# A change to a kernel

A Trainium2 kernel in raw Bass. Each change is traced through the code before it is run; then its result is given, and at the end why.

## The inputs

From the reference program:

~~~python
kernel_name = 'mk_lm_tower_d1_tok_ids4096_r4_dd9431'
~~~

The reference program's inputs, by name, type and shape:

~~~text
x: int32 [2, 2048]
L0_tok_W: float32 [1024, 4100]
L0_tok_b: float32 [1024]
L0_attn_w_qkv: float32 [1536, 1024]
L0_attn_b_qkv: float32 [1536]
L0_attn_w_o: float32 [1024, 1024]
L0_attn_b_o: float32 [1024]
L0_ffn_W_base: float32 [1024, 1024]
L0_ffn_b_base: float32 [1024]
L0_ffn_enc0: float32 [32, 1024]
L0_ffn_enc1: float32 [8, 1024]
L0_ffn_coefs0: float32 [3, 1024, 32]
L0_ffn_coefs1: float32 [3, 1024, 8]
L0_ffn_mask0: bool [3, 1024, 32]
L0_ffn_mask1: bool [3, 1024, 8]
~~~

## The kernel

This version passes the check below. Parts that the changes do not touch are left out, as marked.

~~~python
from contextlib import ExitStack
import numpy as np
import concourse.bass as bass
from concourse import mybir
P = 128
F32 = mybir.dt.float32
F32R = mybir.dt.float32r
BF16 = mybir.dt.bfloat16
I32 = mybir.dt.int32
U8 = mybir.dt.uint8
ALU = mybir.AluOpType
ACT = mybir.ActivationFunctionType
AX = mybir.AxisListType.X
BATCH, SEQ, D, VOCAB, ORDER = 2, 2048, 1024, 1024, 4
HEADS, KV_HEADS, HD = 32, 8, 32
GROUP = HEADS // KV_HEADS
Q_DIM, KV_DIM = HEADS * HD, KV_HEADS * HD
QKV_DIM = Q_DIM + 2 * KV_DIM
EPS = 1e-5
R0, R1, E = 32, 8, 3
R = R0 + R1
SCALING = 16.0 / 32.0
DC = D // P
TOKENS = BATCH * SEQ
CT = 512
CHUNKS = TOKENS // CT
TPC = CT // P
QK_TILES = (Q_DIM + KV_DIM) // P
# ... lines 29 to 36 stand in the diff
GROUPS = ALL_HEADS // GROUP
MASKED = -1e30
K_ROWS, M_ROW = 96, 96
class Steps:
    def __init__(self, eng, sem, base):
        self.eng, self.sem, self.at = eng, sem, base
    def do(self, ins):
        self.at = self.at + 1
        ins.then_inc(self.sem, 1)
        self.eng.wait_ge(self.sem, self.at)
def pass_waits(eng, passed):
    eng.sem_inc(passed, 1)
def part_a(nc, x_ctx, tables, tok_b, w_qkv_t, b_qk, b_v, rope, h_dram, q_hi, q_lo, k_hi, k_lo, v_dram, ident_in):
    with ExitStack() as ctx:
        sb = lambda n, s, d: ctx.enter_context(nc.sbuf_tensor(n, s, d))
        sem = lambda n: ctx.enter_context(nc.semaphore(n))
        w_hi = sb("w_hi", [P, DC, QKV_DIM], F32R)
# ... lines 54 to 73 stand in the diff
        std = sb("std", [P, 1], F32)
# ... lines 75 to 81 stand in the diff
        v_ps = ctx.enter_context(nc.psum_tensor("v_ps", [P, 2, 512], F32))
# ... lines 83 to 91 stand in the diff
        qk_ready, qf_done = sem("qk_ready"), sem("qf_done")
        rot_step, rot_done = sem("rot_step"), sem("rot_done")
        rhi_done, rlo_done = sem("rhi_done"), sem("rlo_done")
        rot_stored = [sem(f"rot_stored{s}") for s in range(2)]
# ... lines 96 to 108 stand in the diff
            sp.dma_start(bv[:], b_v.rearrange("(a d) -> a d", a=1).broadcast_to([P, KV_DIM])).then_inc(consts, 16)
            for c in range(DC):
                if c >= W_SLOTS:
                    sp.wait_ge(w_lo_done, c - W_SLOTS + 1)
                sp.dma_start(w_in[c % W_SLOTS], w_qkv_t[c * P:(c + 1) * P, :]).then_inc(w_loaded[c % W_SLOTS], 16)
# ... lines 114 to 184 stand in the diff
            act.wait_ge(consts, 64)
            def deviation(m, t):
                act.wait_ge(var_ready, m * TPC + t + 1)
# ... lines 188 to 237 stand in the diff
                                        ALU.subtract).then_inc(w_lo_done, 1)
            dve.wait_ge(consts, 64)
            LN_STEPS, ROT_STEPS = 4, 3
# ... lines 241 to 247 stand in the diff
                step.do(nc.vector.bn_stats(stats[:, 0, :], h[:, 0:512]))
                step.do(nc.vector.bn_stats(stats[:, 1, :], h[:, 512:1024]))
                pass_waits(dve, dve_passed)
# ... lines 251 to 261 stand in the diff
                sl = slice(t * P, (t + 1) * P)
                nc.vector.tensor_tensor(x_lo[:, :, sl], tr_ps[:, t % 2], x_hi[:, :, sl].bitcast(F32),
                                        ALU.subtract).then_inc(x_lo_done, 1)
            swap = [i ^ 1 for i in range(32)]
            def rotate(n, f):
# ... lines 267 to 273 stand in the diff
                step.do(nc.vector.stream_shuffle(qsw[:, s, :], qf[:, s, :], swap))
                step.do(nc.vector.tensor_tensor(qsw[:, s, :], qsw[:, s, :], tab[:, 1, :], ALU.mult))
                step.do(nc.vector.tensor_tensor(qrot[:, s, :], qf[:, s, :], tab[:, 0, :], ALU.mult))
                nc.vector.tensor_tensor(qrot[:, s, :], qrot[:, s, :], qsw[:, s, :], ALU.add).then_inc(rot_done, 1)
            def rot_low(n, f):
                dve.wait_ge(rhi_done, n * QK_TILES + f + 1)
                nc.vector.tensor_tensor(rot_lo[:, f % 2, :], qrot[:, f % 2, :], rot_hi[:, f % 2, :].bitcast(F32),
# ... lines 281 to 352 stand in the diff
    return [(c, kc, t, h) for c in range(QC) for kc in range(c + 1) for t in range(TPC) for h in range(GROUP)]
QW = CT // 2
QH = SEQ // QW
STEPS, MAXES = score_steps(), max_units()
NS, NM = len(STEPS), len(MAXES)
FIRST_OF = [min(s for s, (c, _) in enumerate(STEPS) if c == k) for k in range(QH)]
LAST_OF = [max(s for s, (c, _) in enumerate(STEPS) if c == k) for k in range(QH)]
LAST_OF_ROWS = [LAST_OF[2 * k + 1] for k in range(QC)]
FIRST_OF_ROWS = [FIRST_OF[2 * k] for k in range(QC)]
K_LAST = [max(s for s, (_, i) in enumerate(STEPS) if i // 2 == k) for k in range(QC)]
K_FIRST = [min(s for s, (_, i) in enumerate(STEPS) if i // 2 == k) for k in range(QC)]
SLOTS, SUM_SLOTS = 8, 4
SCORE_SLOTS, MAX_BANKS = 2, 3
LAG = 3
LEAD, FIRST_LEAD = 18, 12
TURN_AFTER = 5
def max_entries():
    ends = [max(n for n, u in enumerate(MAXES) if u[0] == c) for c in range(QC)]
    entries = []
    for n in range(NM):
        for c in range(QC - 1):
# ... lines 374 to 376 left out
    return entries + [(NS - 1, "turn", QC - 1)]
ENTRIES = max_entries()
NE = len(ENTRIES)
AT_STEP = [[n for n, e in enumerate(ENTRIES) if e[0] == k] for k in range(NS)]
TURN_OF = [[n for n, e in enumerate(ENTRIES) if e[1:] == ("turn", c)][0] for c in range(QC)]
K_MAX_LAST = [max(n for n, e in enumerate(ENTRIES) if e[1] == "max" and MAXES[e[2]][1] == k) for k in range(QC)]
LAST_MAX = [max(n for n, u in enumerate(MAXES) if u[0] == c) for c in range(QC)]
def entries_in(s, first, last):
    lead = lambda k: min(FIRST_LEAD + k + k // 3, k + LEAD) if first else k + LEAD
    return [(k // NS, n) for k in range(lead(s), lead(s + 1)) if k < NS or not last for n in AT_STEP[k % NS]]
def part_b(nc, q_hi, q_lo, k_hi, k_lo, v_dram, o_dram, den_dram, ident_in, mask_qk, mask_kq):
    with ExitStack() as ctx:
        sb = lambda n, s, d: ctx.enter_context(nc.sbuf_tensor(n, s, d))
        sem = lambda n: ctx.enter_context(nc.semaphore(n))
        qs = [sb(f"qs{c}", [P, GROUP, CT], F32R) for c in range(QC)]
        k_max = sb("k_max", [P, SEQ], F32R)
        k_score = sb("k_score", [P, SEQ], F32R)
        vs = sb("vs", [P, QT, HD], F32)
        ones = sb("ones", [P, HD], F32)
# ... lines 396 to 398 left out
        mpart = sb("mpart", [P, GROUP * TPC, QC], F32)
# ... lines 400 to 402 left out
        ident = sb("ident_b", [P, P], F32)
# ... lines 404 to 407 left out
        mx_ps = ctx.enter_context(nc.psum_tensor("mx_ps", [P, MAX_BANKS, CT], F32))
        od_ps = ctx.enter_context(nc.psum_tensor("od_ps", [P, 2, QW], F32))
        q_loaded = [sem(f"q_loaded{c}") for c in range(QC)]
        k_max_loaded = [sem(f"k_max_loaded{c}") for c in range(QC)]
        k_score_loaded = [sem(f"k_score_loaded{c}") for c in range(QC)]
        v_loaded = [sem(f"v_loaded{c}") for c in range(QC)]
# ... lines 414 to 417 left out
        sum_done, batch_done = sem("sum_done"), sem("batch_done")
        od_copied = sem("od_copied")
        stored = [sem(f"stored{s}") for s in range(2)]
        LOAD, STORE = 3 * 16, 2 * 16
        block = ctx.enter_context(nc.Block())
        def groups(group):
            for g in range(GROUPS):
                group(g, g == 0, g == GROUPS - 1)
        @block.sync
        def _(sp):
            def load_q(g, c):
                for r, q in enumerate((q_hi, q_hi, q_lo)):
                    rows = q[g * P:(g + 1) * P, c * CT:(c + 1) * CT]
                    sp.dma_start(qs[c][r * HD:(r + 1) * HD].bitcast(F32), rows.rearrange("(h d) t -> d h t", d=HD)
                                 ).then_inc(q_loaded[c], 16)
            def load_k(dst, g, c, loaded):
                for r, k in enumerate((k_hi, k_lo, k_hi)):
# ... lines 435 to 442 stand in the diff
                             ).then_inc(stored[c % 2], 16)
                sp.dma_start(den_dram[g * GROUP:(g + 1) * GROUP, c * QW:(c + 1) * QW], od_sb[0:P:HD, c % 2, 1, :]
                             ).then_inc(stored[c % 2], 16)
            def send_rows(g, c):
                sp.wait_ge(m_hi_done, g * QC + c + 1)
                for r, m in enumerate((m_hi, m_lo)):
                    if r == 1:
                        sp.wait_ge(max_done, g * NE + TURN_OF[c] + 1)
                    sp.dma_start(qs[c][M_ROW + r:M_ROW + r + 1].bitcast(F32).rearrange("a h (t p) -> a (h t) p", p=P),
                                 m[:].bitcast(F32)).then_inc(m_rows, 16)
            def group(g, first, last):
                def after_scores(s):
                    sp.wait_ge(st_ready, 2 * (g * NS + s + 1))
                def next_q(c):
                    if not last:
                        after_scores(LAST_OF_ROWS[c])
                        load_q(g + 1, c)
                def next_k_max(c):
                    if not last:
                        sp.wait_ge(max_ready, g * NE + K_MAX_LAST[c] + 1)
                        load_k(k_max, g + 1, c, k_max_loaded)
                def next_k_score(c):
                    if not last:
                        after_scores(K_LAST[c])
                        load_k(k_score, g + 1, c, k_score_loaded)
                def next_v(c):
                    if not last:
# ... lines 470 to 472 left out
                if not first:
# ... lines 474 to 487 left out
                if not last:
                    send_rows(g + 1, 0)
                store(g, 5)
                if not last:
# ... lines 492 to 506 left out
            sp.dma_start(ident[:], ident_in).then_inc(consts, 16)
# ... lines 508 to 517 left out
            for s in range(2):
                sp.wait_ge(stored[s], STORE * GROUPS * QH // 2)
        @block.gpsimd
        def _(pool):
            pool.wait_ge(consts, 80)
            nc.gpsimd.tensor_copy(masks[:], consts_in[:]).then_inc(consts_done, 1)
            def pair_sum(g, s):
                c, i = STEPS[s]
                n, lo = g * NS + s, P if i == c else 0
# ... lines 527 to 530 left out
                nc.gpsimd.tensor_tensor(sums[:, n % SUM_SLOTS, :, lo:QW], a, b, ALU.add).then_inc(sum_done, 1)
# ... lines 532 to 535 left out
        def _(act):
            def exps(g, s, half):
                c, i = STEPS[s]
                n, lo = g * NS + s, P if i == c and half == 1 else 0
# ... lines 540 to 542 left out
                nc.scalar.activation(probs[:, n % SLOTS, half, :, lo:QW], st_ps[:, half, :, lo:QW], ACT.Exp,
                                     scale=float(HD) ** -0.5).then_inc(exp_done, 1)
# ... lines 545 to 559 left out
        def _(dve):
            nc.vector.memset(k_score[M_ROW:P, :].bitcast(F32), 1.0).then_inc(ones_done, 1)
            nc.vector.memset(ones[:], 1.0).then_inc(ones_done, 1)
            def row_max(g, n, unit):
# ... lines 564 to 566 left out
                if unit - 1 in LAST_MAX or (unit == 0 and g > 0):
                    dve.wait_ge(max_all, g * QC + c)
# ... lines 569 to 573 left out
            def maxima_rows(g, n, c):
# ... lines 575 to 577 left out
                if g * QC + c > 0:
                    dve.wait_ge(m_rows, 32 * (g * QC + c))
                nc.vector.tensor_scalar(m_hi[:], mt_ps, -1.0, None, ALU.mult).then_inc(m_hi_done, 1)
                dve.wait_ge(m_hi_done, g * QC + c + 1)
                nc.vector.scalar_tensor_tensor(m_lo[:], mt_ps, -1.0, m_hi[:].bitcast(F32),
                                               ALU.mult, ALU.subtract).then_inc(max_done, 1)
# ... lines 584 to 598 left out
        def _(pe):
            pe.wait_ge(consts_done, 1)
            pe.wait_ge(ones_done, 2)
            def row_scores(g, e, unit):
# ... lines 603 to 610 left out
                mm = nc.tensor.matmul(out, qs[c][0:K_ROWS, h, t * P:(t + 1) * P],
                                      k_max[0:K_ROWS, kc * CT:kc * CT + w], start=True, stop=not diagonal)
                if diagonal:
                    mm = nc.tensor.matmul(out[:, w - P:w], ident_m, mqk, start=False, stop=True)
                mm.then_inc(max_ready, 1)
            def turn(g, e, c):
                pe.wait_ge(max_all, g * QC + c + 1)
                nc.tensor.transpose(mx_ps[0:GROUP * TPC, e % MAX_BANKS, 0:P], mcol[:], ident[:]).then_inc(max_ready, 1)
# ... lines 619 to 627 left out
            def scores(g, s, half):
                c, i = STEPS[s]
                n, kt, diagonal = g * NS + s, 2 * i + half, i == c
                lo = P if diagonal and half == 1 else 0
                if s in FIRST_OF_ROWS and half == 0:
                    pe.wait_ge(m_rows, 32 * (g * QC + FIRST_OF_ROWS.index(s) + 1))
# ... lines 634 to 637 left out
                at = c % 2 * QW
                for h in range(0, GROUP, 2):
                    out = st_ps[:, half, h:h + 2, :]
                    mm = nc.tensor.matmul(out[:, :, lo:QW], k_score[0:M_ROW + 2, kt * P:(kt + 1) * P],
                                          qs[c // 2][0:M_ROW + 2, h:h + 2, at + lo:at + QW], start=True,
                                          stop=not diagonal)
                    if diagonal:
                        mm = nc.tensor.matmul(out[:, :, lo:lo + P], ident_m, mkq, start=False, stop=True)
                mm.then_inc(st_ready, 1)
            def values(g, s):
                c, i = STEPS[s]
                n = g * NS + s
                if s in K_FIRST:
                    pe.wait_ge(v_loaded[i // 2], 16 * (g + 1))
                if s in FIRST_OF and g * QH + c > 0:
                    pe.wait_ge(od_copied, g * QH + c)
                for k in range(2):
                    lo = P if i == c and k == 1 else 0
                    for h in range(GROUP):
                        nc.tensor.matmul(od_ps[h * HD:(h + 1) * HD, 0, lo:QW], vs[:, 2 * i + k, :],
                                         probs[:, n % SLOTS, k, h, lo:QW], start=s in FIRST_OF and k == 0, stop=False)
            def denominators(g, s):
                c, i = STEPS[s]
                n, lo = g * NS + s, P if i == c else 0
# ... lines 662 to 666 left out
                for h in range(GROUP):
                    mm = nc.tensor.matmul(od_ps[h * HD:(h + 1) * HD, 1, lo:QW], ones[:],
                                          sums[:, n % SUM_SLOTS, h, lo:QW], start=False, stop=s in LAST_OF)
                mm.then_inc(batch_done, 1)
# ... lines 671 to 689 left out
            for s in range(NS - LAG, NS):
                pe.wait_ge(exp_done, 2 * ((GROUPS - 1) * NS + s + 1))
                batch(GROUPS - 1, s)
def part_c(nc, o_dram, den_dram, recip_dram, h_dram, w_o_t, b_o, w_base_t, b_base, enc, coefs, mask,
           fourier_t, ident_in, out):
    with ExitStack() as ctx:
        sb = lambda n, s, d: ctx.enter_context(nc.sbuf_tensor(n, s, d))
        sem = lambda n: ctx.enter_context(nc.semaphore(n))
        w_hi = sb("wc_hi", [P, 2, DC, D], F32R)
        w_lo = sb("wc_lo", [P, 2, DC, D], F32R)
# ... lines 700 to 703 left out
        xn = sb("xn_c", [P, D], F32)
        a_hi, a_lo = sb("a_hi", [P, DC, P], F32R), sb("a_lo", [P, DC, P], F32R)
        x_hi, x_lo = sb("xc_hi", [P, DC, P], F32R), sb("xc_lo", [P, DC, P], F32R)
        bo, bb = sb("bo", [P, D], F32), sb("bb", [P, D], F32)
        ident = sb("ident_c", [P, P], F32)
        stats, mv = sb("stats_c", [P, 2, 6], F32), sb("mv_c", [P, 2], F32)
        var, std, rstd = sb("var_c", [P, 1], F32), sb("std_c", [P, 1], F32), sb("rstd_c", [P, 1], F32)
# ... lines 711 to 721 left out
        t2_ps = ctx.enter_context(nc.psum_tensor("t2_ps", [P, DC, P], F32))
        o_ps = ctx.enter_context(nc.psum_tensor("oc_ps", [P, D], F32))
# ... lines 724 to 730 left out
        w_hi_done, w_lo_done = sem("wc_hi_done"), sem("wc_lo_done")
# ... lines 732 to 737 left out
        xn_ready, t2_ready = sem("xn_ready_c"), sem("t2_ready")
        x_hi_done, x_lo_done, f_ready = sem("xc_hi_done"), sem("xc_lo_done"), sem("f_ready")
        out_done, dve_passed = sem("out_done"), sem("dve_passed_c")
        out_stored = [sem(f"out_stored{s}") for s in range(2)]
        EMPTY = 16
# ... lines 743 to 755 left out
        def _(sp):
            for e in range(E):
                for dst, src in ((cf, coefs), (mk8[:], mask)):
                    sp.dma_start(dst[:, :, e], src[e].rearrange("(c p) r -> p c r", p=P)).then_inc(coefs_in, 16)
# ... lines 760 to 763 left out
            def load_w(n):
                if n >= 3:
                    sp.wait_ge(w_lo_done, n - 2)
# ... lines 767 to 775 left out
            sp.dma_start(ident[:], ident_in).then_inc(consts, 16)
            for dst, b in ((bo, b_o), (bb, b_base)):
                sp.dma_start(dst[:], b.rearrange("(a d) -> a d", a=1).broadcast_to([P, D])).then_inc(consts, 16)
# ... lines 779 to 784 left out
            def load_h(t, s):
                sp.dma_start(h_in[:, s, :], h_dram[bass.ds(t * P, P), :]).then_inc(h_loaded[s], 16)
            def load_o(t, s):
# ... lines 788 to 790 left out
                by_head = part.rearrange("(c j) t -> j c t", j=P // HD)
# ... lines 792 to 802 left out
            sp.wait_ge(w_lo_done, NW)
            load_h(1, 1)
            def tile(t, s, first, last):
# ... lines 806 to 811 left out
                sp.dma_start(out[bass.ds(t * P, P), :], h1[:, s, :]).then_inc(out_stored[s], 16)
# ... lines 813 to 817 left out
            for s in range(2):
                sp.wait_ge(out_stored[s], EMPTY + 16 * TILES // 2)
        @block.gpsimd
        def _(pool):
            pool.wait_ge(consts, 64)
            def tile(t, s, first, last):
                pool.wait_ge(h_loaded[s], 16 * loads_of(t, s))
                nc.gpsimd.tensor_tensor(h_in[:, s, :], h_in[:, s, :], bo[:], ALU.add).then_inc(hb_done, 1)
                pool.wait_ge(xn_ready, t + 1)
                nc.gpsimd.tensor_tensor(h1[:, s, :], h1[:, s, :], bb[:], ALU.add).then_inc(h1b_done, 1)
            tiles(pool, tile)
        @block.scalar
        def _(act):
            for s in range(2):
                act.sem_inc(out_stored[s], EMPTY)
            for c in range(NW):
# ... lines 834 to 838 left out
                nc.scalar.copy(w_hi[:, l, k, :], w_in[c % 3]).then_inc(w_hi_done, 1)
# ... lines 840 to 844 left out
            def tile(t, s, first, last):
# ... lines 846 to 850 left out
                nc.scalar.copy(x_hi[:], t2_ps[:]).then_inc(x_hi_done, 1)
# ... lines 852 to 854 left out
        def _(dve):
            dve.sem_inc(out_done, ONE)
# ... lines 857 to 864 left out
            def w_low(c):
                dve.wait_ge(w_hi_done, c + 1)
                nc.vector.tensor_tensor(w_lo[:, c // DC, c % DC, :], w_in[c % 3],
                                        w_hi[:, c // DC, c % DC, :].bitcast(F32), ALU.subtract).then_inc(w_lo_done, 1)
# ... lines 869 to 871 left out
            nc.vector.tensor_scalar(tw, o_ps[0:R, :], SCALING, None, ALU.mult).then_inc(tw_done, 1)
            for c in range(DC + 1):
                if c < DC:
# ... lines 875 to 877 left out
                    nc.vector.tensor_tensor(w_in[n % 3], w_in[n % 3], delta_ps[c % 2], ALU.add).then_inc(wsum_done, 1)
# ... lines 879 to 881 left out
            def attended(t, s, first):
# ... lines 883 to 885 left out
                nc.vector.tensor_tensor(a_f[:], o_in[:, s, 0], o_in[:, s, 2], ALU.mult).then_inc(a_ready, 1)
# ... lines 887 to 889 left out
            def finish(t, s):
                dve.wait_ge(f_ready, t + 1)
                dve.wait_ge(h1b_done, t + 1)
                nc.vector.tensor_tensor(h1[:, s, :], f_ps[:], h1[:, s, :], ALU.add).then_inc(out_done, 1)
            def tile(t, s, first, last):
                dve.wait_ge(o_ready, t + 1)
                dve.wait_ge(hb_done, t + 1)
                dve.wait_ge(out_stored[s], EMPTY + 16 * (loads_of(t, s) - 1))
                nc.vector.tensor_tensor(h1[:, s, :], o_ps[:], h_in[:, s, :], ALU.add).then_inc(h1_done, 1)
# ... lines 899 to 902 left out
                pass_waits(dve, dve_passed)
                st.do(nc.vector.bn_aggr(mv[:], stats[:].rearrange("p a s -> p (a s)")))
                nc.vector.tensor_scalar(var[:], mv[:, 1:2], EPS, None, ALU.add).then_inc(var_ready, 1)
# ... lines 906 to 909 left out
                nc.vector.tensor_scalar(xn[:], h1[:, s, :], mv[:, 0:1], rstd[:], ALU.subtract,
                                        ALU.mult).then_inc(xn_ready, 1)
# ... lines 912 to 914 left out
                if not first:
                    finish(t - 1, 1 - s)
                dve.wait_ge(x_hi_done, t + 1)
                nc.vector.tensor_tensor(x_lo[:], t2_ps[:], x_hi[:].bitcast(F32), ALU.subtract).then_inc(x_lo_done, 1)
# ... lines 919 to 921 left out
            finish(TILES - 1, 1)
        @block.tensor
        def _(pe):
            pe.wait_ge(prep, 4)
            for c in range(DC):
                pe.wait_ge(four_in[c % 3], 16 * (c // 3 + 1))
                for n in range(2):
                    mm = nc.tensor.matmul(o_ps[0:R, n * 512:(n + 1) * 512], wr[:, c, :],
                                          four[c % 3][:, n * 512:(n + 1) * 512], start=(c == 0), stop=(c == DC - 1))
                mm.then_inc(tw_ps_done, 1)
            pe.wait_ge(tw_done, 1)
            pe.wait_ge(consts, 64)
            for c in range(DC):
                if c >= 2:
                    pe.wait_ge(wsum_done, c - 1)
                for n in range(2):
                    mm = nc.tensor.matmul(delta_ps[c % 2][:, n * 512:(n + 1) * 512], enc_sb[:, c * P:(c + 1) * P],
                                          tw[:, n * 512:(n + 1) * 512], start=True, stop=True)
                mm.then_inc(delta_ready, 1)
            pe.wait_ge(w_lo_done, NW)
            def turn_x(t, first):
                pe.wait_ge(xn_ready, t + 1)
                if not first:
                    pe.wait_ge(x_lo_done, t)
                for c in range(DC):
                    mm = nc.tensor.transpose(t2_ps[:, c, :], xn[:, c * P:(c + 1) * P], ident[:])
                mm.then_inc(t2_ready, 1)
            def product(out_ps, x, l, done):
                for c in range(DC):
                    for k, (a, b) in enumerate(((0, 0), (0, 1), (1, 0))):
                        for n in range(2):
                            mm = nc.tensor.matmul(out_ps[:, n * 512:(n + 1) * 512], x[a][:, c, :],
                                                  (w_hi, w_lo)[b][:, l, c, n * 512:(n + 1) * 512],
                                                  start=(c == 0 and k == 0), stop=(c == DC - 1 and k == 2))
                mm.then_inc(done, 1)
            def last_layer(t):
                pe.wait_ge(x_lo_done, t + 1)
                pe.wait_ge(out_done, t + ONE)
                product(f_ps, (x_hi, x_lo), 1, f_ready)
            def tile(t, s, first, last):
                pe.wait_ge(a_lo_done, t + 1)
                if not first:
                    pe.wait_ge(h1_done, t)
                product(o_ps, (a_hi, a_lo), 0, o_ready)
                if not first:
                    last_layer(t - 1)
                turn_x(t, first)
            tiles(pe, tile)
            last_layer(TILES - 1)
def build(nc, x_ctx, t0, t1, t2, t3, tok_b, w_qkv_t, b_qk, b_v, w_o_t, b_o, w_base_t, b_base, enc, coefs, mask,
          rope, fourier_t, ident, mask_qk, mask_kq, out):
    scratch = lambda n, s, d: nc.dram_tensor(n, s, d, kind="Internal").ap()
    h_dram = scratch("h_scratch", [TOKENS, D], F32)
    q_hi = scratch("q_hi_scratch", [BATCH * Q_DIM, SEQ], F32)
# ... lines 976 to 982 stand in the diff
    part_a(nc, x_ctx, (t0, t1, t2, t3), tok_b, w_qkv_t, b_qk, b_v, rope, h_dram, q_hi, q_lo, k_hi, k_lo, v_dram, ident)
    part_b(nc, q_hi, q_lo, k_hi, k_lo, v_dram, o_dram, den_dram, ident, mask_qk, mask_kq)
    part_c(nc, o_dram, den_dram, recip_dram, h_dram, w_o_t, b_o, w_base_t, b_base, enc, coefs, mask,
           fourier_t, ident, out)
def rope_table():
    inv = (1.0 / np.float32(10000.0) ** (np.arange(0, HD, 2, dtype=np.float32) / np.float32(HD))).astype(np.float32)
    ang = np.arange(SEQ, dtype=np.float32)[:, None] * inv[None, :]
    cos, sin = np.cos(ang).T, np.sin(ang).T
    cos = np.repeat(cos, 2, axis=0)
    sin = np.stack([-sin, sin], axis=1).reshape(HD, SEQ)
    tab = np.tile(np.stack([cos, sin], axis=1), (P // HD, 1, 1))
    tab = tab.reshape(P, 2, QC, CT).transpose(2, 0, 1, 3)
    return np.ascontiguousarray(np.concatenate([tab] * BATCH)).astype(np.float32)
def fourier_matrix_t():
    n = D
    o = np.arange(n)
# ... lines 999 to 1006 left out
def kernel(**inputs):
# ... lines 1008 to 1011 left out
    ctx = [np.concatenate([np.full((BATCH, s), VOCAB, x.dtype), x[:, :SEQ - s]], axis=1) for s in (3, 2, 1, 0)]
    ctx = np.stack(ctx, axis=-1).reshape(CHUNKS, TPC, P, ORDER).transpose(2, 0, 1, 3).reshape(P, CHUNKS, TPC * ORDER)
    tok = a["L0_tok_W"].T.reshape(ORDER, VOCAB + 1, VOCAB)
    b_qkv = a["L0_attn_b_qkv"]
    order = np.arange(P)
    arrays = {"x_ctx": ctx}
    arrays.update({f"tok_table{k}": tok[k] for k in range(ORDER)})
    arrays.update({
        "tok_b": a["L0_tok_b"],
        "w_qkv_t": a["L0_attn_w_qkv"].T,
        "b_qk": b_qkv[:Q_DIM + KV_DIM].reshape(QK_TILES, P).T,
        "b_v": b_qkv[Q_DIM + KV_DIM:],
# ... lines 1024 to 1027 left out
        "enc": np.concatenate([a["L0_ffn_enc0"], a["L0_ffn_enc1"]], axis=0),
        "coefs": np.concatenate([a["L0_ffn_coefs0"], a["L0_ffn_coefs1"]], axis=2),
        "mask": np.concatenate([a["L0_ffn_mask0"], a["L0_ffn_mask1"]], axis=2),
        "rope": rope_table(),
        "fourier_t": fourier_matrix_t(),
        "ident": np.eye(P, dtype=np.float32),
# ... lines 1034 to 1046 left out
~~~

## The check

Each version is built for the chip and then run in the instruction-level simulator with its race detector on. The run must end, and the outputs must be finite and agree with the reference within bounds. A version can fail by a data race, a semaphore race, a deadlock, NaN or inf, wrong values, a read of memory that it has not written, or a refusal by the build. The simulator fills memory that was never written with NaN and refuses most reads of bytes that still belong to an earlier tile. The race detector takes semaphore waits and drains, with what follows from them, as order. Queue order serves between TensorE's matmuls and transposes, except in the row-tile case below; on another engine it does not order a compute instruction's write after an earlier compute instruction's read, whatever the distance. It also counts as data races, when nothing orders them, two engines on one PSUM bank and 32-partition quadrant, reads included; two matmuls from different row tiles of one tiling mode into one bank and quadrant; and two Pool instructions in which different Q7 cores both read or both write the same 16 partitions, the cores being counted from each operand's start partition. A wait on an engine's compute instruction covers its earlier compute instructions. Most reads of SBUF or PSUM bytes last written under another tensor's name are refused, padding included.

## Change 1, to the kernel above

~~~diff
--- before.py
+++ after.py
@@ -29,8 +29,7 @@
 Q_TILES = Q_DIM // P
 TILES = TOKENS // P
 W_SLOTS = 4
-V_SLOTS = 4
-NORM_BEHIND = (3, 5, 7, 8)
+NORM_AT, TURN_AT = (1, 3, 5, 7), (5, 7)
 QT = SEQ // P
 QC = SEQ // CT
 ALL_HEADS = BATCH * HEADS
@@ -54,20 +53,18 @@
         w_lo = sb("w_lo", [P, DC, QKV_DIM], F32R)
         x_hi = sb("x_hi", [P, DC, CT], F32R)
         x_lo = sb("x_lo", [P, DC, CT], F32R)
-        hbuf = sb("hbuf", [P, TPC, D], F32)
-        xn = sb("xn", [P, TPC, D], F32)
+        hbuf = sb("hbuf", [P, 2, TPC, D], F32)
         tab = sb("tab", [P, 2, CT], F32)
         rotation = sb("rotation", [P, 6, CT], F32)
         qf, qsw, qrot = (rotation[:, 2 * k:2 * k + 2, :] for k in range(3))
         rot_hi = sb("rot_hi", [P, 2, CT], F32R)
         rot_lo = sb("rot_lo", [P, 2, CT], F32R)
-        vt = sb("vt", [P, V_SLOTS, KV_HEADS, HD], F32)
+        vt = sb("vt", [P, TPC, KV_DIM], F32)
         tokb = sb("tokb", [P, D], F32)
         bqk = sb("bqk", [P, QK_TILES], F32)
         bv = sb("bv", [P, KV_DIM], F32)
         ident = sb("ident", [P, P], F32)
-        idx_all = sb("idx_all", [P, CHUNKS, TPC * ORDER], I32)
-        idx = sb("idx", [P, TPC * ORDER], I32)
+        idx = sb("idx_all", [P, CHUNKS, TPC * ORDER], I32)
         stats = sb("stats", [P, 2, 6], F32)
         mv = sb("mv", [P, 2], F32)
         var = sb("var", [P, 1], F32)
@@ -75,7 +72,7 @@
         rstd = sb("rstd", [P, 2], F32)
         shift = sb("shift", [P, 2], F32)
         w_in = [buf[:, s * QKV_DIM:(s + 1) * QKV_DIM]
-                for buf in (xn[:].rearrange("p t d -> p (t d)"), rotation[:].rearrange("p s t -> p (s t)"))
+                for buf in (hbuf[:, 1].rearrange("p t d -> p (t d)"), rotation[:].rearrange("p s t -> p (s t)"))
                 for s in range(W_SLOTS // 2)]
         tr_ps = ctx.enter_context(nc.psum_tensor("tr_ps", [P, 2, DC, P], F32))
         qk_ps = ctx.enter_context(nc.psum_tensor("qk_ps", [P, 2, CT], F32))
@@ -83,9 +80,9 @@
         consts = sem("consts")
         w_loaded = [sem(f"w_loaded{s}") for s in range(W_SLOTS)]
         w_hi_done, w_lo_done = sem("w_hi_done"), sem("w_lo_done")
-        idx_loaded, idx_copied = sem("idx_loaded"), sem("idx_copied")
+        idx_loaded = sem("idx_loaded")
         gathered = [sem(f"gathered{t}") for t in range(TPC)]
-        h_ready, h_stored = sem("h_ready"), sem("h_stored")
+        h_ready, h_stored = sem("h_ready"), [sem(f"h_stored{t}") for t in range(TPC)]
         ln_step, var_ready, std_ready = sem("ln_step"), sem("var_ready"), sem("std_ready")
         norm_ready, xn_ready, tr_ready = sem("norm_ready"), sem("xn_ready"), sem("tr_ready")
         x_hi_done, x_lo_done = sem("x_hi_done"), sem("x_lo_done")
@@ -96,13 +93,12 @@
         tab_loaded = sem("tab_loaded")
         dve_passed, pool_passed = sem("dve_passed"), sem("pool_passed")
         v_ready, v_done = sem("v_ready"), sem("v_done")
-        v_stored = [sem(f"v_stored{s}") for s in range(V_SLOTS)]
-        EMPTY = 16
-        AHEAD = 2
+        v_stored = [sem(f"v_stored{t}") for t in range(TPC)]
         block = ctx.enter_context(nc.Block())
+        LAST = CHUNKS - 1
         @block.sync
         def _(sp):
-            sp.dma_start(idx_all[:], x_ctx).then_inc(idx_loaded, 16)
+            sp.dma_start(idx[:], x_ctx).then_inc(idx_loaded, 16)
             sp.dma_start(ident[:], ident_in).then_inc(consts, 16)
             sp.dma_start(tokb[:], tok_b.rearrange("(a d) -> a d", a=1).broadcast_to([P, D])).then_inc(consts, 16)
             sp.dma_start(bqk[:], b_qk).then_inc(consts, 16)
@@ -114,71 +110,65 @@
             sp.dma_start(tab[:], rope[0]).then_inc(tab_loaded, 16)
             def store_h(m, t):
                 sp.wait_ge(h_ready, m * TPC + t + 1)
-                sp.dma_start(h_dram[bass.ds(m * CT + t * P, P), :], hbuf[:, t, :]).then_inc(h_stored, 16)
+                sp.dma_start(h_dram[m * CT + t * P:m * CT + (t + 1) * P, :], hbuf[:, m % 2, t, :]
+                             ).then_inc(h_stored[t], 16)
             def store_rotated(n, f):
                 sp.wait_ge(rlo_done, n * QK_TILES + f + 1)
-                hi, lo, row = (q_hi, q_lo, f * P) if f < Q_TILES else (k_hi, k_lo, (f - Q_TILES) * P)
-                at = (slice(None), bass.ds((n % QC) * CT, CT))
+                b, cols = n // QC, slice((n % QC) * CT, (n % QC + 1) * CT)
+                hi, lo, row = (q_hi, q_lo, b * Q_DIM + f * P) if f < Q_TILES else \
+                    (k_hi, k_lo, b * KV_DIM + (f - Q_TILES) * P)
                 for dst, src in ((hi, rot_hi), (lo, rot_lo)):
-                    dst_rows = dst[bass.ds((n // QC) * (Q_DIM if f < Q_TILES else KV_DIM) + row, P), :]
-                    sp.dma_start(dst_rows[at], src[:, f % 2, :].bitcast(F32)).then_inc(rot_stored[f % 2], 16)
-            def chunk(n, last):
-                for f in range(QK_TILES):
-                    if not last and f in NORM_BEHIND:
-                        store_h(n + 1, NORM_BEHIND.index(f))
-                    store_rotated(n, f)
-                if not last:
-                    sp.wait_ge(rot_done, (n + 1) * QK_TILES + AHEAD)
-                    sp.dma_start(tab[:], rope[n + 1]).then_inc(tab_loaded, 16)
-                for t in range(TPC):
-                    sp.wait_ge(v_done, n * TPC + t + 1 + AHEAD)
-                    to = v_dram[bass.ds((n // QC) * KV_HEADS, KV_HEADS), :, bass.ds((n % QC) * TPC + t, 1), :]
-                    sp.dma_start(to.rearrange("g p a w -> p g (a w)"),
-                                 vt[:, t, :, :]).then_inc(v_stored[t], 16)
+                    sp.dma_start(dst[row:row + P, cols], src[:, f % 2, :].bitcast(F32)).then_inc(rot_stored[f % 2], 16)
+            def store_v(n, t):
+                sp.wait_ge(v_done, n * TPC + t + 1)
+                sp.dma_start(v_dram[n // QC, :, (n % QC) * TPC + t, :], vt[:, t, :]).then_inc(v_stored[t], 16)
             for t in range(TPC):
                 store_h(0, t)
-            with sp.Fori(0, CHUNKS - 1) as n:
-                chunk(n, False)
-            chunk(CHUNKS - 1, True)
-            sp.wait_ge(h_stored, 16 * TILES)
+            for n in range(CHUNKS):
+                for t in range(2):
+                    store_v(n, t)
+                for f in range(QK_TILES):
+                    if n < LAST and f in NORM_AT:
+                        store_h(n + 1, NORM_AT.index(f))
+                    store_rotated(n, f)
+                if n < LAST:
+                    sp.wait_ge(rot_done, (n + 1) * QK_TILES)
+                    sp.dma_start(tab[:], rope[n + 1]).then_inc(tab_loaded, 16)
+                for t in range(2, TPC):
+                    store_v(n, t)
+            for t in range(TPC):
+                sp.wait_ge(h_stored[t], 16 * CHUNKS)
+                sp.wait_ge(v_stored[t], 16 * CHUNKS)
             for s in range(2):
-                sp.wait_ge(rot_stored[s], EMPTY + 16 * CHUNKS * QK_TILES)
-            for s in range(V_SLOTS):
-                sp.wait_ge(v_stored[s], EMPTY + 16 * CHUNKS * TPC // V_SLOTS)
+                sp.wait_ge(rot_stored[s], 16 * CHUNKS * QK_TILES)
         @block.gpsimd
         def _(pool):
             pool.wait_ge(idx_loaded, 16)
-            def gather(m, first):
-                nc.gpsimd.tensor_copy(idx[:], idx_all[:, m, :] if first else
-                                      idx_all[:, bass.ds(m, 1), :].rearrange("p a k -> p (a k)")
-                                      ).then_inc(idx_copied, 1)
-                pool.wait_ge(idx_copied, m + 1)
-                if not first:
-                    pool.wait_ge(h_stored, 16 * TPC * m)
+            def gather(m, t, k):
+                if k == 0 and m == 1:
+                    pool.wait_ge(tr_ready, t + 1)
+                if k == 0 and m >= 2:
+                    pool.wait_ge(h_stored[t], 16 * (m - 1))
+                    pool.wait_ge(tr_ready, (m - 2) * TPC + t + 1)
+                if k > 0:
+                    pool.wait_ge(gathered[t], 16 * (m * ORDER + k))
+                pass_waits(pool, pool_passed)
+                j = t * ORDER + k
+                nc.gpsimd.indirect_dma_start(
+                    hbuf[:, m % 2, t, :], None, tables[k], bass.IndirectOffsetOnAxis(ap=idx[:, m, j:j + 1], axis=0),
+                    compute_op=ALU.bypass if k == 0 else ALU.add).then_inc(gathered[t], 16)
+            for pair in ((0, 1), (2, 3)):
+                for k in range(ORDER):
+                    for t in pair:
+                        gather(0, t, k)
+            for m in range(1, CHUNKS):
                 for k in range(ORDER):
                     for t in range(TPC):
-                        if k == 0 and not first:
-                            pool.wait_ge(xn_ready, m * TPC - TPC + t + 1)
-                        if k > 0:
-                            pool.wait_ge(gathered[t], 16 * (m * ORDER + k))
-                        pass_waits(pool, pool_passed)
-                        j = t * ORDER + k
-                        nc.gpsimd.indirect_dma_start(
-                            hbuf[:, t, :], None, tables[k],
-                            bass.IndirectOffsetOnAxis(ap=idx[:, j:j + 1], axis=0),
-                            compute_op=ALU.bypass if k == 0 else ALU.add).then_inc(gathered[t], 16)
-                for t in range(TPC):
-                    pool.wait_ge(gathered[t], 16 * (m + 1) * ORDER)
-            gather(0, True)
-            with pool.Fori(1, CHUNKS) as m:
-                gather(m, False)
+                        gather(m, t, k)
+            for t in range(TPC):
+                pool.wait_ge(gathered[t], 16 * CHUNKS * ORDER)
         @block.scalar
         def _(act):
-            act.sem_inc(qf_done, AHEAD)
-            for s in range(2):
-                act.sem_inc(rot_stored[s], EMPTY)
-            for s in range(V_SLOTS):
-                act.sem_inc(v_stored[s], EMPTY)
             for c in range(DC):
                 act.wait_ge(w_loaded[c % W_SLOTS], 16 * (c // W_SLOTS + 1))
                 nc.scalar.copy(w_hi[:, c, :], w_in[c % W_SLOTS]).then_inc(w_hi_done, 1)
@@ -188,50 +178,58 @@
                 nc.scalar.activation(std[:], var[:], ACT.Sqrt).then_inc(std_ready, 1)
             def normalise(m, t):
                 act.wait_ge(norm_ready, m * TPC + t + 1)
-                if not (isinstance(m, int) and m == 0):
-                    act.wait_ge(tr_ready, m * TPC - TPC + t + 1)
-                nc.scalar.activation(xn[:, t, :], hbuf[:, t, :], ACT.Identity, scale=rstd[:, t % 2:t % 2 + 1],
-                                     bias=shift[:, t % 2:t % 2 + 1]).then_inc(xn_ready, 1)
+                if m == 0:
+                    act.wait_ge(w_lo_done, DC)
+                else:
+                    act.wait_ge(h_stored[t], 16 * (m + 1))
+                nc.scalar.activation(hbuf[:, max(m, 1) % 2, t, :], hbuf[:, m % 2, t, :], ACT.Identity,
+                                     scale=rstd[:, t % 2:t % 2 + 1], bias=shift[:, t % 2:t % 2 + 1]
+                                     ).then_inc(xn_ready, 1)
             def x_high(m, t):
-                if not (isinstance(m, int) and m == 0):
-                    act.wait_ge(v_ready, m * TPC - TPC + t + 1)
+                if m > 0 and t < 2:
+                    act.wait_ge(qk_ready, m * QK_TILES)
+                if m > 0 and t >= 2:
+                    act.wait_ge(v_ready, (m - 1) * TPC + t + 1)
                 act.wait_ge(tr_ready, m * TPC + t + 1)
                 nc.scalar.copy(x_hi[:, :, t * P:(t + 1) * P], tr_ps[:, t % 2]).then_inc(x_hi_done, 1)
             def add_bias(n, f):
-                act.wait_ge(qk_ready, n * QK_TILES + f + 1)
-                act.wait_ge(rot_done, n * QK_TILES + f + 1)
+                at = n * QK_TILES + f
+                act.wait_ge(qk_ready, at + 1)
+                if at >= 2:
+                    act.wait_ge(rot_done, at - 1)
                 nc.scalar.activation(qf[:, f % 2, :], qk_ps[:, f % 2, :], ACT.Identity,
                                      bias=bqk[:, f:f + 1]).then_inc(qf_done, 1)
             def rot_high(n, f):
-                act.wait_ge(rot_done, n * QK_TILES + f + 1 + AHEAD)
-                act.wait_ge(rot_stored[f % 2], EMPTY + 32 * (n * (QK_TILES // 2) + f // 2))
+                at = n * QK_TILES + f
+                act.wait_ge(rot_done, at + 1)
+                if at >= 2:
+                    act.wait_ge(rot_stored[f % 2], 32 * (at // 2))
                 nc.scalar.copy(rot_hi[:, f % 2, :], qrot[:, f % 2, :]).then_inc(rhi_done, 1)
-            def chunk(n, last):
+            for t in range(0, TPC, 2):
+                for k in range(2):
+                    deviation(0, t + k)
+                    normalise(0, t + k)
+                for k in range(2):
+                    x_high(0, t + k)
+            for n in range(CHUNKS):
                 for f in range(QK_TILES):
+                    if f == QK_TILES - 1 and n < LAST:
+                        x_high(n + 1, 0)
+                        x_high(n + 1, 1)
                     add_bias(n, f)
                     if f >= 1:
                         rot_high(n, f - 1)
-                    if not last and f - 1 in NORM_BEHIND:
-                        normalise(n + 1, NORM_BEHIND.index(f - 1))
-                    if not last and f in NORM_BEHIND:
-                        deviation(n + 1, NORM_BEHIND.index(f))
-                for t in range(TPC):
-                    if not last:
-                        x_high(n + 1, t)
-                    if t == 0:
-                        rot_high(n, QK_TILES - 1)
-            for t in range(TPC):
-                deviation(0, t)
-                normalise(0, t)
-            for t in range(TPC):
-                x_high(0, t)
-            with act.Fori(0, CHUNKS - 1) as n:
-                chunk(n, False)
-            chunk(CHUNKS - 1, True)
+                    if n < LAST and f - 1 in NORM_AT:
+                        normalise(n + 1, NORM_AT.index(f - 1))
+                    if n < LAST and f in NORM_AT:
+                        deviation(n + 1, NORM_AT.index(f))
+                if n < LAST:
+                    x_high(n + 1, 2)
+                rot_high(n, QK_TILES - 1)
+                if n < LAST:
+                    x_high(n + 1, 3)
         @block.vector
         def _(dve):
-            dve.sem_inc(rot_done, AHEAD)
-            dve.sem_inc(v_done, AHEAD)
             for c in range(DC):
                 dve.wait_ge(w_hi_done, c + 1)
                 nc.vector.tensor_tensor(w_lo[:, c, :], w_in[c % W_SLOTS], w_hi[:, c, :].bitcast(F32),
@@ -241,7 +239,7 @@
             def layer_norm(m, t):
                 at = m * TPC + t
                 step = Steps(dve, ln_step, at * LN_STEPS)
-                h = hbuf[:, t, :]
+                h = hbuf[:, m % 2, t, :]
                 dve.wait_ge(gathered[t], 16 * ORDER * (m + 1))
                 nc.vector.tensor_tensor(h, h, tokb[:], ALU.add).then_inc(h_ready, 1)
                 dve.wait_ge(h_ready, at + 1)
@@ -251,11 +249,11 @@
                 step.do(nc.vector.bn_aggr(mv[:], stats[:].rearrange("p a s -> p (a s)")))
                 nc.vector.tensor_scalar(var[:], mv[:, 1:2], EPS, None, ALU.add).then_inc(var_ready, 1)
                 dve.wait_ge(std_ready, at + 1)
-                if not (isinstance(m, int) and m == 0 and t < 2):
+                if at >= 2:
                     dve.wait_ge(xn_ready, at - 1)
                 step.do(nc.vector.reciprocal(rstd[:, t % 2:t % 2 + 1], std[:]))
                 nc.vector.tensor_scalar(shift[:, t % 2:t % 2 + 1], mv[:, 0:1], rstd[:, t % 2:t % 2 + 1], -1.0,
-                                               ALU.mult, ALU.mult).then_inc(norm_ready, 1)
+                                        ALU.mult, ALU.mult).then_inc(norm_ready, 1)
                 dve.wait_ge(norm_ready, at + 1)
             def x_low(m, t):
                 dve.wait_ge(x_hi_done, m * TPC + t + 1)
@@ -267,7 +265,7 @@
                 at = n * QK_TILES + f
                 step = Steps(dve, rot_step, at * ROT_STEPS)
                 s = f % 2
-                dve.wait_ge(qf_done, at + 1 + AHEAD)
+                dve.wait_ge(qf_done, at + 1)
                 if f == 0:
                     dve.wait_ge(tab_loaded, 16 * (n + 1))
                 pass_waits(dve, dve_passed)
@@ -281,72 +279,89 @@
                                         ALU.subtract).then_inc(rlo_done, 1)
             def values(n, t):
                 dve.wait_ge(v_ready, n * TPC + t + 1)
-                dve.wait_ge(v_stored[t], EMPTY + 16 * n)
-                by_head = lambda a: a.rearrange("p (h w) -> p h w", w=HD)
-                nc.vector.tensor_tensor(vt[:, t], by_head(v_ps[:, t % 2, 0:KV_DIM]), by_head(bv[:]), ALU.add
-                                        ).then_inc(v_done, 1)
-            def chunk(n, last):
+                if n > 0:
+                    dve.wait_ge(v_stored[t], 16 * n)
+                nc.vector.tensor_tensor(vt[:, t], v_ps[:, t % 2, 0:KV_DIM], bv[:], ALU.add).then_inc(v_done, 1)
+            for t in range(0, TPC, 2):
+                layer_norm(0, t)
+                layer_norm(0, t + 1)
+                x_low(0, t)
+                x_low(0, t + 1)
+            for n in range(CHUNKS):
+                values(n, 0)
+                values(n, 1)
                 for f in range(QK_TILES):
+                    if f == QK_TILES - 1 and n < LAST:
+                        x_low(n + 1, 0)
+                        x_low(n + 1, 1)
                     rotate(n, f)
                     if f >= 1:
                         rot_low(n, f - 1)
-                    if f in NORM_BEHIND and not last:
-                        layer_norm(n + 1, NORM_BEHIND.index(f))
-                for t in range(TPC):
-                    values(n, t)
-                    if not last:
-                        x_low(n + 1, t)
-                    if t == 0:
-                        rot_low(n, QK_TILES - 1)
-            for t in range(TPC):
-                layer_norm(0, t)
-            for t in range(TPC):
-                x_low(0, t)
-            with dve.Fori(0, CHUNKS - 1) as n:
-                chunk(n, False)
-            chunk(CHUNKS - 1, True)
+                    if n < LAST and f in NORM_AT:
+                        layer_norm(n + 1, NORM_AT.index(f))
+                values(n, 2)
+                if n < LAST:
+                    x_low(n + 1, 2)
+                rot_low(n, QK_TILES - 1)
+                values(n, 3)
+                if n < LAST:
+                    x_low(n + 1, 3)
         @block.tensor
         def _(pe):
             pe.wait_ge(consts, 64)
-            pe.wait_ge(w_lo_done, DC)
             def transpose(m, t):
                 at = m * TPC + t
                 pe.wait_ge(xn_ready, at + 1)
-                if not (isinstance(m, int) and m == 0 and t < 2):
+                if at >= 2:
                     pe.wait_ge(x_lo_done, at - 1)
                 for c in range(DC):
-                    mm = nc.tensor.transpose(tr_ps[:, t % 2, c, :], xn[:, t, c * P:(c + 1) * P], ident[:])
+                    mm = nc.tensor.transpose(tr_ps[:, t % 2, c, :], hbuf[:, max(m, 1) % 2, t, c * P:(c + 1) * P],
+                                             ident[:])
                 mm.then_inc(tr_ready, 1)
-            def chunk(n, last):
-                pe.wait_ge(x_lo_done, (n + 1) * TPC)
+            def queries_keys(n, f):
+                at = n * QK_TILES + f
+                if f == 0:
+                    pe.wait_ge(x_lo_done, (n + 1) * TPC)
+                if at >= 2:
+                    pe.wait_ge(qf_done, at - 1)
+                for c in range(DC):
+                    w = (w_hi[:, c, f * P:(f + 1) * P], w_lo[:, c, f * P:(f + 1) * P])
+                    x = (x_hi[:, c, :], x_lo[:, c, :])
+                    for k, (a, b) in enumerate(((0, 0), (0, 1), (1, 0))):
+                        mm = nc.tensor.matmul(qk_ps[:, f % 2, :], w[a], x[b], start=(c == 0 and k == 0),
+                                              stop=(c == DC - 1 and k == 2))
+                mm.then_inc(qk_ready, 1)
+            def values(n, t):
+                at = n * TPC + t
+                pe.wait_ge(x_lo_done, at + 1)
+                if at >= 2:
+                    pe.wait_ge(v_done, at - 1)
+                for c in range(DC):
+                    w = (w_hi[:, c, Q_DIM + KV_DIM:], w_lo[:, c, Q_DIM + KV_DIM:])
+                    x = (x_hi[:, c, t * P:(t + 1) * P], x_lo[:, c, t * P:(t + 1) * P])
+                    for k, (a, b) in enumerate(((0, 0), (1, 0), (0, 1))):
+                        mm = nc.tensor.matmul(v_ps[:, t % 2, 0:KV_DIM], x[b], w[a], start=(c == 0 and k == 0),
+                                              stop=(c == DC - 1 and k == 2))
+                mm.then_inc(v_ready, 1)
+            transpose(0, 0)
+            transpose(0, 1)
+            pe.wait_ge(w_lo_done, DC)
+            values(0, 0)
+            values(0, 1)
+            transpose(0, 2)
+            transpose(0, 3)
+            for n in range(CHUNKS):
+                if n > 0:
+                    values(n, 0)
+                    values(n, 1)
                 for f in range(QK_TILES):
-                    pe.wait_ge(qf_done, n * QK_TILES + f + 1)
-                    for c in range(DC):
-                        w = (w_hi[:, c, f * P:(f + 1) * P], w_lo[:, c, f * P:(f + 1) * P])
-                        x = (x_hi[:, c, :], x_lo[:, c, :])
-                        for k, (a, b) in enumerate(((0, 0), (0, 1), (1, 0))):
-                            mm = nc.tensor.matmul(qk_ps[:, f % 2, :], w[a], x[b], start=(c == 0 and k == 0),
-                                                  stop=(c == DC - 1 and k == 2))
-                    mm.then_inc(qk_ready, 1)
-                if not last:
-                    transpose(n + 1, 0)
-                    transpose(n + 1, 1)
-                for t in range(TPC):
-                    pe.wait_ge(v_done, n * TPC + t + 1)
-                    for c in range(DC):
-                        w = (w_hi[:, c, Q_DIM + KV_DIM:], w_lo[:, c, Q_DIM + KV_DIM:])
-                        x = (x_hi[:, c, t * P:(t + 1) * P], x_lo[:, c, t * P:(t + 1) * P])
-                        for k, (a, b) in enumerate(((0, 0), (1, 0), (0, 1))):
-                            mm = nc.tensor.matmul(v_ps[:, t % 2, 0:KV_DIM], x[b], w[a], start=(c == 0 and k == 0),
-                                                  stop=(c == DC - 1 and k == 2))
-                    mm.then_inc(v_ready, 1)
-                    if not last and 0 < t < TPC - 1:
-                        transpose(n + 1, t + 1)
-            for t in range(TPC):
-                transpose(0, t)
-            with pe.Fori(0, CHUNKS - 1) as n:
-                chunk(n, False)
-            chunk(CHUNKS - 1, True)
+                    queries_keys(n, f)
+                    if n < LAST and f in TURN_AT:
+                        transpose(n + 1, TURN_AT.index(f))
+                for t in range(2, TPC):
+                    values(n, t)
+                    if n < LAST:
+                        transpose(n + 1, t)
 def score_steps():
     return [(c, i) for c in range(QH) for i in [c] + list(range(c))]
 def max_units():
@@ -435,8 +450,9 @@
                     sp.dma_start(dst[r * HD:(r + 1) * HD, c * CT:(c + 1) * CT].bitcast(F32),
                                  k[g * HD:(g + 1) * HD, c * CT:(c + 1) * CT]).then_inc(loaded[c], 16)
             def load_v(g, c):
-                sp.dma_start(vs[:, c * TPC:(c + 1) * TPC, :], v_dram[g, :, c * TPC:(c + 1) * TPC, :]
-                             ).then_inc(v_loaded[c], 16)
+                b, h = g // KV_HEADS, g % KV_HEADS
+                sp.dma_start(vs[:, c * TPC:(c + 1) * TPC, :],
+                             v_dram[b, :, c * TPC:(c + 1) * TPC, h * HD:(h + 1) * HD]).then_inc(v_loaded[c], 16)
             def store(g, c):
                 sp.wait_ge(od_copied, g * QH + c + 1)
                 sp.dma_start(o_dram[g * P:(g + 1) * P, c * QW:(c + 1) * QW], od_sb[:, c % 2, 0, :]
@@ -976,7 +992,7 @@
     q_lo = scratch("q_lo_scratch", [BATCH * Q_DIM, SEQ], F32)
     k_hi = scratch("k_hi_scratch", [BATCH * KV_DIM, SEQ], F32)
     k_lo = scratch("k_lo_scratch", [BATCH * KV_DIM, SEQ], F32)
-    v_dram = scratch("v_scratch", [GROUPS, P, QT, HD], F32)
+    v_dram = scratch("v_scratch", [BATCH, P, QT, KV_DIM], F32)
     o_dram = scratch("o_scratch", [BATCH * Q_DIM, SEQ], F32)
     den_dram = scratch("den_scratch", [ALL_HEADS, SEQ], F32)
     recip_dram = scratch("recip_scratch", [ALL_HEADS, SEQ], F32)
~~~

### Trace

1. Hunks in diff order.
 - Constants: `V_SLOTS` and `NORM_BEHIND` go; `NORM_AT = (1,3,5,7)` and `TURN_AT = (5,7)` arrive.
 - Buffers: `hbuf` becomes `[P, 2, TPC, D]`, `xn` goes, `vt` is `[P, TPC, KV_DIM]`, `idx` holds all chunks, `w_in` slots 0 and 1 move into `hbuf[:, 1]`.
 - Semaphores: `idx_copied`, `EMPTY` and `AHEAD` go; `h_stored` and `v_stored` are one per t.
 - Sync: unrolled stores and new order.
 - Pool: gathers read `idx` directly; the per-chunk trailing waits on `gathered` go.
 - Scalar: `normalise` writes `hbuf`; `x_high`, `add_bias`, `rot_high` get conditional waits.
 - Vector and tensor: reordered, unrolled; values 0 and 1 precede the query tiles.
 - Part B and build: `v_dram` is `[BATCH, P, QT, KV_DIM]`.

2. Space. `hbuf` is 2·4·1024·4 = 32768 bytes, equal to the former `hbuf` plus `xn` (16384 each). `vt` stays 4·256·4 = 4096. The small `idx` goes. No growth. `w_in` needs 2·1536 = 3072 floats of the 4096 in `hbuf[:, 1]`, and 3072 of 3072 in `rotation`.

3. Does anything overwrite `w_in` too early? `normalise(0, t)` writes `hbuf[:, 1, t]` after `act.wait_ge(w_lo_done, DC)`, which follows every copy and every subtraction. Chunk 0 gathers go to `hbuf[:, 0]`. Chunk 1 gathers wait for `tr_ready >= t + 1`, and that transpose waited for the normalise. `rotation` is first written after `qk_ready`, behind the tensor engine's `pe.wait_ge(w_lo_done, DC)`. Both views bear their tensor's own name.

4. `max(m, 1) % 2` gives 1, 1, 0, 1 for m = 0, 1, 2, 3. From m = 1 on, the activation works in place, so the raw h must be stored first: `act.wait_ge(h_stored[t], 16 * (m + 1))`, 32 at m = 1, the full sum of stores 0 and 1. That wait itself is sound.

5. Startup order. Vector runs layer_norm 0 and 1, then x_low 0 and 1. Scalar runs deviation/normalise 0 and 1, then x_high 0 and 1. Tensor transposes 0 and 1, does values(0,0), (0,1) on `x_lo_done` 1 and 2, then transposes 2 and 3 with `x_lo_done >= 1` and 2. `layer_norm(0,2)` wants `xn_ready >= 1`. No cycle here.

6. Middle chunk n. `layer_norm(n+1,0)` at f=1 follows `rot_low(n,0)`, whose `rhi_done` comes from scalar at f=1 before `deviation`. Scalar's `normalise(n+1,0)` at f=2 needs `store_h(n+1,0)`, which sync reaches after `store_rotated(n,0)`; rot_low(n,0) is done. Tensor transposes (n+1,0) after f=5; scalar normalised it at f=2. Tile 1 is turned after f=7 and normalised at f=4. `x_high(n+1,0)` before add_bias(n,9) wants `qk_ready >= 10(n+1)`; tile 9's matmul needs only `qf_done >= 10n + 8`, given by add_bias(n,7). No deadlock.

7. Tail of the chunk. values(n,2) wants `v_done >= 4n + 1`; transpose(n+1,2) wants `x_lo_done >= 4(n+1) + 1`, done at vector f=9; values(n,3) wants `v_done >= 4n + 2`; transpose(n+1,3) wants tile 1's x_low. Scalar goes x_high 2, rot_high 9, x_high 3, and vector matches. For n = LAST the x calls vanish on all engines alike. Columns of x for tiles 0 and 1 are overwritten after all queries and earlier values have finished; tiles 2 and 3 wait for `v_ready`.

8. PSUM. `tr_ps` slots are two banks each, rewritten after `x_lo_done >= at - 1` (at = 4: 3, covering tile 2). `qk_ps` is rewritten after `qf_done >= at - 1`. `v_ps` banks follow `v_done >= at - 1`. Vector reads `tr_ps` only after `x_hi_done`. No bank is shared at one time.

9. Rotation buffers. `rot_high` waits `32 * (at // 2)`: at = 11 gives 160, five earlier odd stores of two DMAs. `rot_stored` has no later pair in flight at that wait. `qsw` is protected through `qf_done` and add_bias's `rot_done >= at - 1`; `qrot` by that and the step waits after rot_low.

10. `v_dram`: store writes `[P, 256]` at a QT index; `load_v` takes columns `h * HD` with b = g // 8. Values match head g = b·8 + h. `v_stored[t] >= 16n` precedes each rewrite of `vt[:, t]`.

11. Now the pool's gathers. Is `hbuf[:, 0, t]` free for m = 2? Waits are `h_stored[t] >= 16` and `tr_ready >= t + 1`, whose targets look right. But can another increment meet the first? `store_h(0, 0)` is waited for by nobody before `store_h(1, 0)` is issued: `normalise(0, 0)` waits on `norm_ready` and `w_lo_done`, and the tile's first chunk 1 gather waits only on `tr_ready`. Two DMAs can therefore be in flight on `h_stored[0]`, and 16 can be made of parts of both.

12. The same question for `gathered[t]`. Pool issues gather(1,0,3) after `gathered[0] >= 16 * 7`, then t = 1, 2, 3, then gather(2,0,0). That one waits for `h_stored[0] >= 16` and `tr_ready >= 1`, both concerning chunk 0. Nothing waits for gather(1,0,3), because `pool.wait_ge(gathered[t], 16 * (m + 1) * ORDER)` per chunk is removed and the replacement stands only after the last chunk.

13. Vector's layer_norm(1,0) waits `gathered[0] >= 16 * 4 * 2 = 128`. Increments that can reach it: eight gathers of chunks 0 and 1, plus gather(2,0,0), which is not ordered after that wait. The Trainium skill's DMA page says exactly this: engines finish independently, and with two DMAs in flight on one semaphore the wait can pass before the first has landed. Being on one queue does not order the two DMAs' increments. The step also holds at later m: gather(m+1,t,0) waits only for chunk m-1.

14. Does an indirect path close it? `pass_waits` only increments `pool_passed`. The waits in gather(1,1..3,3) concern other semaphores and k = 2. For m = 1 the `tr_ready` wait does imply the chunk 0 gathers landed, so the hole opens at m = 2.

15. Ranking. Layout, space, counts and engine order close. The unordered increments on `gathered[t]` come first, then those on `h_stored[0]`; a data race on `hbuf` would follow from either. The forecast is a semaphore race at the vector wait for chunk 1's gathers. The doubt left is whether the detector counts DMA increments of one queue as ordered.

Verdict before the run: it fails with a semaphore race (chance of passing: 27 in 100).

### Result

The version failed with a semaphore race.

~~~text
SemaphoreRace: DVE (I-1995) waits for semaphore $108 gathered0 >= 128, which can be met by Pool (I-545) (incremented it to 80), Pool (I-565) (incremented it to 96), Pool (I-585) (incremented it to 112), Pool (I-605) (incremented it to 128) and also by Pool (I-545) (incremented it to 80), Pool (I-565) (incremented it to 96), Pool (I-585) (incremented it to 112), Pool (I-626) (incremented it to 144): on hardware the wait may pass after either.
~~~

## Trying a fix

Steps 12 and 13: I-545, I-565 and I-585 take `gathered0` to 112; gather(1,0,3), I-605, completes 128, but unordered gather(2,0,0), I-626, can replace it. Each tile's first gather must await its previous chunk. Step 11's `h_stored[0]` overlap needs the same cure in `store_h`.

~~~diff
--- before.py
+++ after.py
@@ -111,4 +111,6 @@
             def store_h(m, t):
                 sp.wait_ge(h_ready, m * TPC + t + 1)
+                if m > 0:
+                    sp.wait_ge(h_stored[t], 16 * m)
                 sp.dma_start(h_dram[m * CT + t * P:m * CT + (t + 1) * P, :], hbuf[:, m % 2, t, :]
                              ).then_inc(h_stored[t], 16)
@@ -151,5 +153,5 @@
                     pool.wait_ge(h_stored[t], 16 * (m - 1))
                     pool.wait_ge(tr_ready, (m - 2) * TPC + t + 1)
-                if k > 0:
+                if m > 0 or k > 0:
                     pool.wait_ge(gathered[t], 16 * (m * ORDER + k))
                 pass_waits(pool, pool_passed)
~~~

Each gather and each h store on a tile's semaphore now follows all the increments that earlier waits count. Both new waits ask only for DMAs already issued by the same queue, so they add no cycle and no memory. The remaining risk is a second fault in the reordered engines or in the new `v_dram` layout; the recount of counts, slots and PSUM banks found none. Chance of passing: 85 in 100.

The patched version passed the check.

The pass confirms both hunks together; neither was tested alone, and the patched version was not run on a chip. The patch cures the fault with real waits. It gives up the overlap of a tile's last gather with its next chunk's first, and the sync queue now waits for earlier h stores. From m = 2 on, `normalise(m - 1, t)` already ordered the stores; a wait for `h_stored[t] >= 16` before gather (1,t,0) could stand in place of the first hunk (not run).

## Why change 1 failed

In the starting kernel `pool.wait_ge(gathered[t], 16 * (m + 1) * ORDER)` ended every chunk. The change left it only after the last one.

The deciding rule is in the message and on the Trainium skill's DMA page: the engines finish independently, and with two DMAs in flight on one semaphore a wait can pass before the first has landed. A chip is exposed too: `layer_norm(1, 0)` could read rows before the last table is added (not run).

The trace in hindsight. The forecast of a semaphore race was right, and steps 12 and 13 decided it. The result settles step 15's doubt: increments of DMAs issued from one queue are not taken as ordered. Step 11's second fault, stores 0 and 1 both open on `h_stored[0]` while the pool waits for 16, is not in the message and was not run alone. The patched version lacks it: `store_h` issues store 1 only after `h_stored[t] >= 16`.

To carry over. When a per-chunk wait for a DMA's completion is removed, check for each remaining wait on that semaphore that every DMA it does not count is still issued after that wait, or after all the increments that it counts have arrived. Pay most attention to the first DMA of each new chunk, whose wait may be skipped by a condition such as `if k > 0:`.
